# A change to a kernel

A Trainium2 kernel in Tile for eight cores. Each change is traced through the code before it is run; then its result is given, and at the end why.

## The inputs

From the reference program:

~~~python
kernel_name = 'mk_seq_preln_d1_jaxref_r8_90b794'
~~~

The reference program's inputs, by name, type and shape, before any split over the cores:

~~~text
L0_attn_x: bfloat16 [4, 1024, 128]
L0_attn_wq: bfloat16 [128, 128]
L0_attn_w_down: bfloat16 [128, 64]
L0_attn_wk_up: bfloat16 [64, 128]
L0_attn_wv_up: bfloat16 [64, 128]
L0_attn_wo: bfloat16 [128, 128]
L0_ffn_gate_w: bfloat16 [8, 128]
L0_ffn_gate_k: bfloat16 [8, 128, 512]
L0_ffn_up_k: bfloat16 [8, 128, 512]
L0_ffn_down_k: bfloat16 [8, 512, 128]
L0_ffn_sh_gate: bfloat16 [128, 256]
L0_ffn_sh_up: bfloat16 [128, 256]
L0_ffn_sh_down: bfloat16 [256, 128]
~~~

## The kernel

This version passes the check below. Parts that the changes do not touch are left out, as marked.

~~~python
import numpy as np
import ml_dtypes
from contextlib import ExitStack
from concourse import mybir, bass
BF = mybir.dt.bfloat16
F32 = mybir.dt.float32
I32 = mybir.dt.int32
ACT = mybir.ActivationFunctionType
ALU = mybir.AluOpType
AX = mybir.AxisListType
B, T, E, H, D = 4, 1024, 128, 16, 8
NE, F, FS = 8, 512, 256
EPS = 1e-5
SCALE = float(1.0 / np.sqrt(D))
SAFE = 70.0
def _guard_tabs():
    e = np.arange(128)
    hb = (e[:, None] // 8 == e[None, :] // 8).astype(np.float32)
    q, key = np.arange(128)[:, None], np.arange(256)[None, :]
    nm = np.where(key // 32 <= q // 16, 0.0, -1e30)
    return np.concatenate([hb, nm, np.ones((128, 1))], axis=1).astype(np.float32)
def input_shard_spec():
    return {"L0_attn_x": (("core_a", "core_b"), None, None)}
def _rope():
    inv = 1.0 / 10000.0 ** (np.arange(0, D, 2, dtype=np.float32) / D)
    ang = np.outer(np.arange(T, dtype=np.float32), inv)
    e = np.arange(E)
    cos = np.cos(ang)[:, (e % D) // 2].T
    sin = np.sin(ang)[:, (e % D) // 2].T * np.where(e % 2 == 0, -1.0, 1.0)[:, None]
    return np.stack([cos, sin], axis=1).astype(ml_dtypes.bfloat16)
def _consts():
    c = np.zeros((128, 320), np.float32)
    c[:, 0:128] = np.eye(128)
    key, q = np.arange(128)[:, None], np.arange(64)[None, :]
    c[:, 128:192] = (key // 32) <= (q // 16)
    c[:, 192:256] = c[:, 128:192]
    for h in range(16):
        c[8 * h:8 * h + 8, 256 + h] = 1.0
    return c.astype(ml_dtypes.bfloat16)
def kernel(tc, ins, outs):
    nc = tc.nc
    x, out = ins["L0_attn_x"], outs[0]
    wq, wd = ins["L0_attn_wq"], ins["L0_attn_w_down"]
    wk, wv, wo = ins["L0_attn_wk_up"], ins["L0_attn_wv_up"], ins["L0_attn_wo"]
    gw, gk, uk, dk = ins["L0_ffn_gate_w"], ins["L0_ffn_gate_k"], ins["L0_ffn_up_k"], ins["L0_ffn_down_k"]
    sg, su, sd = ins["L0_ffn_sh_gate"], ins["L0_ffn_sh_up"], ins["L0_ffn_sh_down"]
    ropek_d = nc.inline_tensor(_rope(), name="ropek_tab")
    cst_d = nc.inline_tensor(_consts(), name="cst_tab")
    gt_d = nc.inline_tensor(_guard_tabs(), name="guard_tab")
    id32_d = nc.inline_tensor(np.eye(128, dtype=np.float32), name="id32_tab")
    with tc.sbuf_pool(name="w", bufs=1) as W, tc.sbuf_pool(name="wk", bufs=2) as K, \
            tc.psum_pool(name="ps", bufs=1) as PS, ExitStack() as stack:
        PA = stack.enter_context(tc.psum_pool(name="pa", bufs=1))
        def ps2(name, dtype=F32, shape=None):
            return PA.tile(shape or [128, 1024], dtype, tag="s", bufs=2, name=name)
        def psp(name, dtype=F32, shape=None):
            return PA.tile(shape or [128, 512], dtype, tag="p", bufs=1, name=name)
        def pst(name, dtype=F32, shape=None):
            return PS.tile(shape or [128, 512], dtype, tag="t", bufs=1, name=name)
        epst = W.tile([128, 1], F32, name="epst")
        nc.vector.memset(epst[:], EPS)
        zt = W.tile([128, 512], BF, name="zt")
        nc.vector.memset(zt[:], 0.0)
        wsq = W.tile([128, 1], F32, name="wsq")
        s2_pe = nc.tensor.snap((nc.tensor.partition_id() & 1) * 2)
        s2_dv = nc.vector.snap((nc.vector.partition_id() & 1) * 2)
        xt = W.tile([128, 2, 4, E], BF, name="xt")
        xr = x[0].rearrange("(hh p i) e -> hh p (i e)", i=4, hh=2)
        nc.sync.dma_start(out=xt[:, 0].rearrange("p i e -> p (i e)"), in_=xr[0])
        cst = W.tile([128, 320], BF, name="cst")
        nc.scalar.dma_start(out=cst[:], in_=cst_d[:])
        wd_s = W.tile([E, 64], BF, name="wd_s")
        nc.scalar.dma_start(out=wd_s[:], in_=wd[:])
        nc.sync.dma_start(out=xt[:, 1].rearrange("p i e -> p (i e)"), in_=xr[1])
        wkv_s = W.tile([64, 2, E], BF, name="wkv_s")
        nc.sync.dma_start(out=wkv_s[:, 0], in_=wk[:])
        nc.sync.dma_start(out=wkv_s[:, 1], in_=wv[:])
        nc.scalar.activation(wsq[:], epst[:], ACT.Sqrt, bias=epst[:])
        wq2 = W.tile([E, 2, E], BF, name="wq2")
        nc.sync.dma_start(out=wq2[:, 0], in_=wq[:])
        ropek = W.tile([128, 2, T], BF, name="ropek")
        nc.sync.dma_start(out=ropek[:, :, 0:512], in_=ropek_d[:, :, 0:512])
        nc.sync.dma_start(out=ropek[:, :, 512:], in_=ropek_d[:, :, 512:])
        ropeq = ropek[:].rearrange("e a (r i) -> e a r i", i=4)
        wo_s = W.tile([E, E], BF, name="wo_s")
        nc.sync.dma_start(out=wo_s[:], in_=wo[:])
        id32 = W.tile([128, 128], F32, name="id32")
        nc.sync.dma_start(out=id32[:], in_=id32_d[:])
        gtab = W.tile([128, 385], F32, name="gtab")
        nc.sync.dma_start(out=gtab[:], in_=gt_d[:])
        gw_s = W.tile([NE, E], BF, name="gw_s")
        nc.sync.dma_start(out=gw_s[:], in_=gw[:])
        sgu_s = W.tile([E, 2, FS], BF, name="sgu_s")
        nc.sync.dma_start(out=sgu_s[:, 0], in_=sg[:])
        nc.sync.dma_start(out=sgu_s[:, 1], in_=su[:])
        sd_s = W.tile([128, 2, E], BF, name="sd_s")
        nc.sync.dma_start(out=sd_s[:], in_=sd[:].rearrange("(p c) d -> p c d", c=2))
        gk_s = W.tile([E, NE, F], BF, name="gk_s")
        uk_s = W.tile([E, NE, F], BF, name="uk_s")
        dk_s = W.tile([128, NE, 4, E], BF, name="dk_s")
        for e0 in range(0, NE, 4):
            nc.sync.dma_start(out=gk_s[:, e0:e0 + 4], in_=gk[e0:e0 + 4].rearrange("n d f -> d n f"))
            nc.sync.dma_start(out=uk_s[:, e0:e0 + 4], in_=uk[e0:e0 + 4].rearrange("n d f -> d n f"))
            nc.sync.dma_start(out=dk_s[:, e0:e0 + 4], in_=dk[e0:e0 + 4].rearrange("n (p c) d -> p n c d", c=4))
        ident = cst[:, 0:128]
        dmask = cst[:, 128:256]
        hm = W.tile([128, H], F32, name="hm")
        nc.gpsimd.tensor_copy(out=hm[:], in_=cst[:, 256:272])
        va = W.tile([128, 8, H, 9], BF, name="va")
        nc.gpsimd.memset(va[:, :, :, 8:9], 1.0)
        warm = ps2("warm")
        nc.tensor.matmul(warm[:, 0:256], lhsT=zt[:, 0:128], rhs=zt[:, bass.ds(s2_pe, 256)], start=True, stop=True)
        for m in range(2):
            nc.tensor.matmul(warm[:, 512 * m:512 * m + 512], lhsT=zt[:, 0:128], rhs=zt[:], start=True, stop=True)
        wdv = W.tile([128, 1], BF, name="wdv")
        nc.vector.tensor_copy(out=wdv[:], in_=zt[:, bass.ds(s2_dv, 1)])
        def swap_pairs(eng, dst, src):
            d3 = dst.rearrange("k (n two) -> k n two", two=2)
            s3 = src.rearrange("k (n two) -> k n two", two=2)
            for a in range(2):
                if eng is nc.scalar:
                    eng.copy(out=d3[:, :, a], in_=s3[:, :, 1 - a])
                else:
                    eng.tensor_copy(out=d3[:, :, a], in_=s3[:, :, 1 - a])
        swap_pairs(nc.gpsimd, wq2[:, 1], wq2[:, 0])
        mv = W.tile([128, 2, 4, 2], F32, name="mv")
        rs = W.tile([128, 2, 4], F32, name="rs")
        xn = W.tile([128, 2, 4, E], BF, name="xn")
        xnT = W.tile([E, 256, 4], BF, name="xnT")
        xnf = xnT[:].rearrange("e p i -> e (p i)")
        wex = W.tile([128, 1], F32, name="wex")
        st = W.tile([128, 2, 4, 6], F32, name="st")
        def bn_stats(hh, i):
            nc.vector.bn_stats(out=st[:, hh, i], in_=xt[:, hh, i])
        def bn_aggr(hh):
            for i in range(4):
                nc.vector.bn_aggr(out=mv[:, hh, i], in_=st[:, hh, i])
        nb1 = W.tile([128, 2], F32, name="nb1")
        def ln1_norm(hh, i, eng):
            rsc = rs[:, hh, i:i + 1]
            if eng is nc.scalar:
                eng.activation(xn[:, hh, i], xt[:, hh, i], ACT.Identity, scale=rsc, bias=nb1[:, i:i + 1])
            else:
                eng.tensor_scalar(out=xn[:, hh, i], in0=xt[:, hh, i], scalar1=mv[:, hh, i, 0:1], scalar2=rsc,
                                  op0=ALU.subtract, op1=ALU.mult)
        def ln1_transpose(hh, g, ps):
            pt = ps("pt", BF, [128, 1024])
            ptv = pt[:, 0:256].rearrange("e (i p) -> e i p", i=2)
            for i in range(2):
                nc.tensor.transpose(ptv[:, i], xn[:, hh, 2 * g + i], ident)
            return ptv
        def ln1_evac(hh, g, ptv, eng):
            xh = xnf[:, 512 * hh:512 * hh + 512].rearrange("e (p i) -> e p i", i=4)[:, :, 2 * g:2 * g + 2]
            if eng is nc.scalar:
                eng.copy(out=xh, in_=ptv.rearrange("e i p -> e p i"))
            else:
                eng.tensor_copy(out=xh, in_=ptv.rearrange("e i p -> e p i"))
        qm = W.tile([128, 2, H, 256], BF, name="qm")
        qT = W.tile([128, 512], BF, name="qT")
        kT = W.tile([128, T], BF, name="kT")
        def proj_q_mm(hf, ps):
            q_ps = ps("q_ps")
            for a in range(2):
                nc.tensor.matmul(q_ps[:, 256 * a:256 * a + 256], lhsT=wq2[:, a],
                                 rhs=xnT[:, 128 * hf:128 * hf + 128, bass.ds(s2_pe, 2)], start=True, stop=True)
            return q_ps
        def proj_q_mult(hf, q_ps):
            tmp = K.tile([128, 2, 256], BF, name="rtmp")
            nc.vector.tensor_tensor(out=tmp[:].rearrange("e a (r j) -> e a r j", j=2),
                                    in0=q_ps[:, 0:512].rearrange("e (a r j) -> e a r j", a=2, j=2),
                                    in1=ropeq[:, :, 128 * hf:128 * hf + 128, bass.ds(s2_dv, 2)], op=ALU.mult)
            return tmp
        def proj_q_add(hf, tmp):
            nc.vector.tensor_tensor(out=qT[:, 256 * hf:256 * hf + 256], in0=tmp[:, 0], in1=tmp[:, 1], op=ALU.add)
        def proj_q(hf, ps):
            proj_q_add(hf, proj_q_mult(hf, proj_q_mm(hf, ps)))
        def mask_q(hf, h, eng):
            dst, src, sc = qm[:, hf, h], qT[:, 256 * hf:256 * hf + 256], hm[:, h:h + 1]
            if eng is nc.scalar:
                nc.scalar.activation(dst, src, ACT.Copy, scale=sc)
            else:
                eng.tensor_scalar_mul(dst, src, sc)
        def proj_k_mm(lo, n, ps):
            k_ps = ps("k_ps")
            for a in range(2):
                nc.tensor.matmul(k_ps[:, n * a:n * a + n], lhsT=wk2[:, a], rhs=xnf[:, lo:lo + n], start=True, stop=True)
            return k_ps
        def proj_k_mult(lo, n, k_ps):
            tmp = K.tile([128, 2, n], BF, name=f"rtmp{n}")
            nc.vector.tensor_tensor(out=tmp[:], in0=k_ps[:, 0:2 * n].rearrange("e (a n) -> e a n", a=2),
                                    in1=ropek[:, :, lo:lo + n], op=ALU.mult)
            return tmp
        def proj_k_add(lo, n, tmp):
            nc.vector.tensor_tensor(out=kT[:, lo:lo + n], in0=tmp[:, 0], in1=tmp[:, 1], op=ALU.add)
        def proj_k(lo, n, ps):
            proj_k_add(lo, n, proj_k_mult(lo, n, proj_k_mm(lo, n, ps)))
        def proj_v(c, ps):
            v_ps = ps("v_ps")
            for t in (2 * c, 2 * c + 1):
                nc.tensor.matmul(v_ps[:, 128 * (t % 2):128 * (t % 2) + 128], lhsT=xnf[:, 128 * t:128 * t + 128], rhs=wvc[:],
                                 start=True, stop=True)
            nc.vector.tensor_copy(out=va[:, 2 * c:2 * c + 2, :, 0:8],
                                  in_=v_ps[:, 0:256].rearrange("k (t h d) -> k t h d", t=2, d=8))
        def emit_scores(hf, o_ps, pieces):
# ... lines 205 to 215 left out
            p_sb = K.tile([128, 2, 512], BF, name="p_sb", bufs=8)
            nc.scalar.activation(p_sb[:, :, 0:off], s_ps[:].rearrange("k (b n) -> k b n", b=2)[:, :, 0:off], ACT.Exp, scale=SCALE)
            def mask():
                dst = [(o, n) for (pair, t, o, q0, n) in locs if t >= 4 * hf]
                if dst:
# ... lines 221 to 223 left out
                    else:
                        step = dst[1][0] - dst[0][0]
                        assert all(o == step * k for k, (o, n) in enumerate(dst))
                        pd = p_sb[:].rearrange("k b (c n) -> k b c n", n=step)[:, :, 0:len(dst), 0:64]
                        md = dmask[:, 0:64]
                    sh = [128, 2, pd.shape[2], pd.shape[3]]
                    nc.vector.tensor_tensor(out=pd, in0=pd, in1=md.unsqueeze(1).unsqueeze(1).to_broadcast(sh), op=ALU.mult)
            def av():
                todo = []
                for (pair, t, o, q0, n) in locs:
                    for b in range(2):
                        for m in range(2):
                            c0 = 128 * m - q0
                            if c0 <= -128:
                                continue
                            lo = max(c0, 0)
                            todo.append((lo - c0, m, 2 * pair + b, b, o + lo, t))
                todo.sort(key=lambda z: -z[0])
                return [lambda a=a: one(*a) for a in todo]
            def one(p0, m, h, b, lo, t):
                nc.tensor.matmul(o_ps[p0:128, 144 * m + 9 * h:144 * m + 9 * h + 9], lhsT=p_sb[:, b, lo:lo + 128 - p0],
                                 rhs=va[:, t, h], start=False, stop=False, skip_group_check=True)
            return mask, av
        gT = W.tile([E, NE], F32, name="gT")
        x2bs, xcs = {}, {}
        top2 = W.tile([128, 2, 8], F32, name="top2")
        nc.gpsimd.memset(top2[:], 3e38)
        mhalf = W.tile([128, 2], F32, name="mhalf")
        nc.gpsimd.memset(mhalf[:], -0.5)
        memo = {}
        def wt(shape, dtype, name):
            if name not in memo:
                memo[name] = W.tile(shape, dtype, name=name)
            return memo[name]
        def transition(hf, o_ps, mk_y, redo=False):
            cpy = (lambda o, i: nc.scalar.copy(out=o, in_=i)) if hf else (lambda o, i: nc.vector.tensor_copy(out=o, in_=i))
            an = wt([128, 2, H, D], BF, name=f"an{hf}")
            if not redo:
                ov = o_ps[:, 0:288].rearrange("p (m h n) -> p m h n", m=2, n=9)
                rden = wt([128, 2, H], F32, name=f"rden{hf}")
                for m in range(2):
                    nc.vector.reciprocal(rden[:, m], ov[:, m, :, 8])
                for m in range(2):
                    nc.vector.tensor_tensor(out=an[:, m], in0=ov[:, m, :, 0:8], in1=rden[:, m].unsqueeze(2).to_broadcast([128, H, D]), op=ALU.mult)
            yield
            aT_ps = pst("aT_ps", BF, [128, 1024])
            for m in range(2):
# ... lines 271 to 306 left out
            for j in range(2):
                nc.tensor.transpose(x2_ps[:, 128 * j:128 * j + 128], xn2[:, j], id32[:])
            x2f = wt([E, 256], F32, name=f"x2f{hf}")
            x2b = wt([E, 256], BF, name=f"x2b{hf}")
            yield
            cpy(x2f[:], x2_ps[:, 0:256])
            cpy(x2b[:], x2_ps[:, 0:256])
            yield
            lg_ps = pst("lg_ps")
            for j in range(2):
                nc.tensor.matmul(lg_ps[:, NE * j:NE * j + NE], lhsT=x2f[:, 128 * j:128 * j + 128], rhs=gT[:], start=True, stop=True)
            lg = lg_ps[:, 0:16].rearrange("p (j n) -> p j n", j=2)
            yield
            top = wt([128, 2, 8], F32, name=f"top{hf}")
            for j in range(2):
                nc.vector.max(out=top[:, j], in_=lg[:, j])
            z = wt([128, 2, NE], F32, name=f"z{hf}")
            th = wt([128, 2, NE], F32, name=f"th{hf}")
            ex = wt([128, 2, NE], F32, name=f"ex{hf}")
            nc.vector.tensor_tensor(out=z[:], in0=top[:, :, 0:1].to_broadcast([128, 2, NE]), in1=lg, op=ALU.subtract)
            pick = wt([128, 2, NE], F32, name=f"pick{hf}")
            nc.vector.tensor_copy(out=top2[:, :, 0:2], in_=top[:, :, 0:2])
            for j in range(2):
                nc.vector.match_replace(out=pick[:, j], in_to_replace=top2[:, j], in_values=lg[:, j], imm_value=3e38)
            yield
            nc.scalar.activation(th[:], z[:], ACT.Tanh, scale=0.5)
            num = wt([128, 2, NE], F32, name=f"num{hf}")
            nc.gpsimd.tensor_scalar_add(z[:], th[:], 1.0)
            nc.gpsimd.tensor_scalar(out=num[:], in0=th[:], scalar1=-1.0, scalar2=1.0, op0=ALU.mult, op1=ALU.add)
            nc.gpsimd.tensor_scalar(out=pick[:], in0=pick[:], scalar1=1e38, scalar2=None, op0=ALU.is_ge)
            yield
            nc.vector.reciprocal(z[:], z[:])
            nc.gpsimd.tensor_tensor(out=ex[:], in0=num[:], in1=z[:], op=ALU.mult)
            nc.gpsimd.tensor_tensor(out=pick[:], in0=pick[:], in1=ex[:], op=ALU.mult)
            yield
            den = wt([128, 2], F32, name=f"den{hf}")
            nc.vector.reduce_sum(out=den[:], in_=ex[:], axis=AX.X)
            nc.vector.reciprocal(den[:], den[:])
            cw = wt([128, 2, NE], BF, name=f"cw{hf}")
            nc.gpsimd.tensor_tensor(out=cw[:], in0=pick[:], in1=den[:].unsqueeze(2).to_broadcast([128, 2, NE]), op=ALU.mult)
            xc = wt([E, NE, 256], BF, name=f"xc{hf}")
            xnb = wt([128, 2, E], BF, name=f"xnb{hf}")
            (nc.vector if redo else nc.gpsimd).tensor_copy(out=xnb[:], in_=xn2[:])
            dg = wt([128, 2, NE, 128], BF, name=f"dg{hf}")
            def diag(g, j, eng=nc.gpsimd):
                eng.tensor_tensor(out=dg[:, j, 4 * g:4 * g + 4], in0=ident.unsqueeze(1).to_broadcast([128, 4, 128]),
                                  in1=cw[:, j, 4 * g:4 * g + 4].unsqueeze(2).to_broadcast([128, 4, 128]), op=ALU.mult)
            x2bs[hf], xcs[hf] = x2b, xc
            for g in range(2):
                for j in range(1 if hf else 2):
                    diag(g, j)
            if hf:
                yield
                diag(0, 1, nc.vector)
                yield
                diag(1, 1, nc.vector)
            for n in range(0, NE, 2):
                yield
                xc_ps = pst("xc_ps")
                for n1 in range(2):
                    for j in range(2):
                        nc.tensor.matmul(xc_ps[:, 256 * n1 + 128 * j:256 * n1 + 128 * j + 128], lhsT=xnb[:, j], rhs=dg[:, j, n + n1],
                                         start=True, stop=True)
                yield
                cpy(xc[:, n:n + 2].rearrange("e n t -> e (n t)"), xc_ps[:])
        class Pair:
            def __init__(self, y_ps, ws, x2, ux, split):
                self.y, self.ws, self.x2, self.ux, self.split = y_ps, ws, x2, ux, split
                self.sl = K.tile([128, 512], BF, name="sl", bufs=3)
                self.a = K.tile([128, 512], BF, name="a", bufs=4)
            def tile(self, name):
                return PF.tile([128, 512], F32, tag="f", bufs=5, name=name)
            def mm(self, ps, k, w, rhs):
                nc.tensor.matmul(ps[:, 256 * k:256 * k + 256], lhsT=w, rhs=rhs, start=True, stop=True)
            def first(self):
                self.p0 = self.tile("f0")
                (g0, u0, _), (g1, u1, _) = self.ws
                self.mm(self.p0, 0, g0, self.x2)
                self.mm(self.p0, 1, *((u0, self.ux) if self.split else (g1, self.x2)))
            def second(self):
                self.p1 = self.tile("f1")
                (g0, u0, _), (g1, u1, _) = self.ws
                self.mm(self.p1, 0, *((g1, self.x2) if self.split else (u0, self.ux)))
                self.mm(self.p1, 1, u1, self.ux)
            def silu(self):
                if self.split:
                    for k, ps in enumerate((self.p0, self.p1)):
                        nc.scalar.activation(self.sl[:, 256 * k:256 * k + 256], ps[:, 0:256], ACT.Silu)
                else:
                    nc.scalar.activation(self.sl[:], self.p0[:], ACT.Silu)
            def mult(self):
                if self.split:
                    for k, ps in enumerate((self.p0, self.p1)):
                        c = slice(256 * k, 256 * k + 256)
                        nc.vector.tensor_tensor(out=self.a[:, c], in0=ps[:, 256:512], in1=self.sl[:, c], op=ALU.mult)
                else:
                    nc.vector.tensor_tensor(out=self.a[:], in0=self.p1[:], in1=self.sl[:], op=ALU.mult)
            def down(self, k):
                for j in range(2):
                    nc.tensor.matmul(self.y[:, 128 * j:128 * j + 128], lhsT=self.a[:, 256 * k + 128 * j:256 * k + 128 * j + 128],
                                     rhs=self.ws[k][2], start=False, stop=False, skip_group_check=True)
        sgv = sgu_s[:].rearrange("d g (p c) -> d g c p", c=2)
        gkv = gk_s[:].rearrange("d n (p c) -> d n c p", c=4)
        ukv = uk_s[:].rearrange("d n (p c) -> d n c p", c=4)
        NB = 2 + 4 * NE
        LAG = 6
        def pair(hf, p):
            x2b, xc = x2bs[hf], xcs[hf]
            if p == 0:
                return Pair(ys[hf], [(sgv[:, 0, c], sgv[:, 1, c], sd_s[:, c]) for c in range(2)], x2b[:], x2b[:], False)
            n, c0 = divmod(2 * p - 2, 4)
            ws = [(gkv[:, n, c], ukv[:, n, c], dk_s[:, n, c]) for c in (c0, c0 + 1)]
            return Pair(ys[hf], ws, x2b[:], xc[:, n], hf == 1 and 2 * p + 2 == NB)
        def ffn(hook):
            ps = []
            for i in range(2 * NB + LAG):
                p, k = divmod(i, 2)
                if p < NB:
                    if k == 0:
                        ps.append(pair(p // (NB // 2), p % (NB // 2)))
                        ps[p].first()
                    else:
                        ps[p].second()
                if k == 0 and 0 <= p - 1 < NB:
                    ps[p - 1].silu()
                if k == 1 and 0 <= p - 1 < NB:
                    ps[p - 1].mult()
                if i >= LAG:
                    ps[(i - LAG) // 2].down(k)
                if i in (NB + LAG + 2, 2 * NB + LAG - 1):
                    send(i // NB - 1, ys[i // NB - 1])
                hook(i)
        ovw = out[:].rearrange("b (hf p s j) e -> hf p b (s j e)", hf=2, p=128, s=2)
        def send(hf, y_ps):
            mine = W.tile([128, 256], BF, name=f"mine{hf}")
            every = W.tile([128, 8, 256], BF, name=f"every{hf}")
            nc.vector.tensor_copy(out=mine[:], in_=y_ps[:, 0:256])
            with tc.collective(replica_groups=[list(range(8))], shared_outs=[every[:]], sems=1) as cc:
                (recv,) = cc.sems
                cc.remote_dma_broadcast_einops(every[:], mine[:], remote_sem=recv, repeat="R p f -> S p R f")
                cc.wait_inc(recv, 16, acquire=[every[:]])
            ev = every[:].rearrange("p (b s) f -> p b (s f)", s=2)
            for b in range(2):
                eng = nc.scalar if (hf == 1 and b == 1) else nc.sync
                eng.dma_start(out=ovw[hf][:, 2 * b:2 * b + 2], in_=ev[:, 2 * b:2 * b + 2])
        def masks(hf, lo, hi, eng=nc.vector):
            if eng is nc.gpsimd:
                sh = [128, hi - lo, 256]
                eng.tensor_tensor(out=qm[:, hf, lo:hi], in0=qT[:, 256 * hf:256 * hf + 256].unsqueeze(1).to_broadcast(sh),
                                  in1=cst[:, 256 + lo:256 + hi].unsqueeze(2).to_broadcast(sh), op=ALU.mult)
                return
            for h in range(lo, hi):
                mask_q(hf, h, eng)
        MANUAL = {mybir.EngineType.PE, mybir.EngineType.DVE, mybir.EngineType.Activation}
        oB = PS.tile([128, 512], F32, tag="o", bufs=1, name="oB")
        oA = PS.tile([128, 512], F32, tag="y", bufs=1, name="oA")
        def keep_warm(n):
            for _ in range(n):
                nc.tensor.matmul(oA[:, 0:128], lhsT=zt[:, 0:128], rhs=zt[:, 0:128], start=True, stop=True, skip_group_check=True)
        with tc.manual_schedule(engines=MANUAL):
# ... lines 467 to 473 left out
            wdT = W.tile([64, E], BF, name="wdT")
            sd = W.tile([128, 2, 4], F32, name="sd")
# ... lines 476 to 481 left out
            wk2 = W.tile([E, 2, E], BF, name="wk2")
            wvc = W.tile([E, E], BF, name="wvc")
# ... lines 484 to 516 left out
        ys = {}
        def mk_y(hf, tag):
            def f():
                if hf not in ys:
                    ys[hf] = PS.tile([128, 512], F32, tag=tag, bufs=1, name=f"y{hf}")
                return ys[hf]
            return f
        mxq = W.tile([128, 1], F32, name="mxq")
        mxk = W.tile([128, 2], F32, name="mxk")
        gfl = W.tile([128, 2], F32, name="gfl")
        cnt = W.tile([1, 1], I32, name="cnt")
        def absmax(dst, src):
            nc.vector.tensor_reduce(out=dst, in_=src, axis=AX.X, op=ALU.max, apply_absolute_value=True)
        def guard_bound():
            absmax(mxk[:, 1:2], kT[:, 512:1024])
            nc.vector.tensor_tensor(out=mxk[:, 0:1], in0=mxk[:, 0:1], in1=mxk[:, 1:2], op=ALU.max)
            nc.vector.tensor_tensor(out=gfl[:, 0:1], in0=mxk[:, 0:1], in1=mxq[:], op=ALU.mult)
            yield
            b_ps = psp("b_ps")
            nc.tensor.matmul(b_ps[:, 0:1], lhsT=gtab[:, 0:128], rhs=gfl[:, 0:1], start=True, stop=True)
            nc.vector.tensor_scalar(out=gfl[:, 1:2], in0=b_ps[:, 0:1], scalar1=SCALE, scalar2=SAFE, op0=ALU.mult, op1=ALU.is_le)
            yield
            c_ps = psp("c_ps")
            nc.tensor.matmul(c_ps[0:1, 0:1], lhsT=gfl[:, 1:2], rhs=gtab[:, 384:385], start=True, stop=True)
            nc.vector.tensor_copy(out=cnt[:], in_=c_ps[0:1, 0:1])
        def safe_head(h):
            o_ps = psp("so_ps")
            sv = K.tile([128, 1024], F32, name="sv", bufs=1)
            sp = K.tile([128, 1024], BF, name="sp", bufs=1)
            pT = K.tile([128, 1024], BF, name="pT", bufs=1)
            mx = K.tile([128, 4], F32, name="smx", bufs=1)
            rd = K.tile([128, 4], F32, name="srd", bufs=1)
# ... lines 549 to 571 left out
            for u in range(2):
                nc.vector.tensor_scalar_mul(memo["an0"][:, u, bass.ds(h, 1)], ov[:, u:u + 1, 0:8], rd[:, u:u + 1])
            oav = oA[:, 0:288].rearrange("p (m h n) -> p m h n", m=2, n=9)
            for m in range(2):
                nc.vector.tensor_copy(out=oav[:, m, bass.ds(h, 1)], in_=ov[:, 2 + m:3 + m])
        engs = mybir.ALL_ENGINES
        trB = transition(0, oB, mk_y(0, "o"))
        gb = guard_bound()
        tiles = [(0, oB, [(2 * g, 0), (2 * g + 1, 0)]) for g in range(4)]
        tiles += [(0, oB, [(2 * g, 3), (2 * g, 1), (2 * g + 1, 3), (2 * g + 1, 1)]) for g in range(4)]
        tiles += [(0, oB, [(4 * g + k, 2) for k in range(4)]) for g in range(2)]
        NT0 = len(tiles)
        tiles += [(1, oA, [(p, 0), (p, 1)]) for p in range(8)] + [(1, oA, [(p, 2), (p, 3)]) for p in range(6)]
        tiles += [(1, oA, [(2 * g, 4), (2 * g + 1, 4)]) for g in range(2)]
        tiles += [(1, oA, [(2 * g, 6), (2 * g + 1, 6), (4 + g, 4)]) for g in range(4)]
        tiles += [(1, oA, [(2 * g, 7), (2 * g, 5), (2 * g + 1, 7), (2 * g + 1, 5)]) for g in range(4)]
        tiles += [(1, oA, [(p, 2), (p, 3)]) for p in range(6, 8)]
        NT = len(tiles)
        fin, avq = [], []
        stepsB = (2, 3, 3, 4, 5, 7, 9, 10, 11, 12, 13, 14, 15, 19, 20, 21, 22, 23, 24, 25, 26)
        def hook0(g):
            if g == 0:
                masks(0, 4, 8)
            if g == 1:
                masks(0, 8, 12)
                proj_k(128, 256, psp)
            if g == 2:
                proj_v(0, pst)
                proj_k(384, 128, psp)
            if g == 3:
                proj_v(1, pst)
            if g == 4:
                memo["pt0"] = ln1_transpose(1, 0, pst)
                ln1_evac(1, 0, memo["pt0"], nc.vector)
            if g == 5:
                memo["pt1"] = ln1_transpose(1, 1, psp)
                ln1_evac(1, 1, memo["pt1"], nc.vector)
            if g == 6:
                proj_q(1, psp)
                for p in (3, 5, 7):
                    masks(1, 2 * p, 2 * p + 2, nc.gpsimd)
            if g == 7:
                masks(1, 0, 2)
            if g == 8:
                masks(1, 2, 4)
            if g == 9:
                gT_ps = pst("gT_ps", BF, [128, 1024])
                nc.tensor.transpose(gT_ps[:, 0:NE], gw_s[:], ident[0:NE, 0:NE])
                nc.vector.tensor_copy(out=gT[:], in_=gT_ps[:, 0:NE])
                nc.tensor.matmul(oA[:, 0:288], lhsT=zt[:, 0:128], rhs=zt[:, 0:288], start=True, stop=False, skip_group_check=True)
# ... lines 622 to 636 left out
        with tc.manual_schedule(engines=MANUAL):
            for g in range(NT + 3):
# ... lines 639 to 644 left out
                if g >= NT:
                    nc.tensor.matmul(wps[:], lhsT=zt[:, 0:128], rhs=zt[:], start=True, stop=True)
                if 0 <= g - 3:
                    avq += fin[g - 3][1]()
                    n = len(avq) if g >= NT - 1 or g == NT0 + 2 else 10
                    for f in avq[:n]:
                        f()
                    avq = avq[n:]
                hook0(g) if g < NT0 else hook1(g - NT0)
            nok = nc.values_load(cnt[:], engines=engs, min_val=0, max_val=128)
        with tc.If(nok < 128, preferred_fallthrough_block=True):
            with tc.For_i(0, H, hint_engines=()) as h:
                safe_head(h)
            for _ in transition(0, None, mk_y(0, "o"), redo=True):
                pass
        stack.close()
        PF = stack.enter_context(tc.psum_pool(name="pf", bufs=1, reuse_waits="tile"))
        trA = transition(1, oA, mk_y(1, "y"))
        stepsA = (0, 2, 4, 6, 9, 15, 17, 18, 20, 23, 24, 26, 28, 30, 31, 32, 34, 38, 40, 46, 48, 54, 56)
        def hook(i):
            for _ in range(stepsA.count(i)):
                next(trA, None)
        with tc.manual_schedule(engines=MANUAL):
            ffn(hook)
~~~

## The check

Each version is built for the chip and then run in the instruction-level simulator with its race detector on. The run must end, and the outputs must be finite and agree with the reference within bounds. A version can fail by a data race, a semaphore race, a deadlock, NaN or inf, wrong values, a read of memory that it has not written, or a refusal by the build. The simulator fills memory that was never written with NaN and refuses most reads of bytes that still belong to an earlier tile. Tile gives a tile its slot at its first write; tiles of one tag take their slots in the order in which the code first writes them, while other ready work may be reordered; a deadlock over slots is found when the kernel is built.

## Change 1, to the kernel above

~~~diff
--- before.py
+++ after.py
@@ -13,12 +13,17 @@
 EPS = 1e-5
 SCALE = float(1.0 / np.sqrt(D))
 SAFE = 70.0
+CAP = 96
 def _guard_tabs():
     e = np.arange(128)
     hb = (e[:, None] // 8 == e[None, :] // 8).astype(np.float32)
     q, key = np.arange(128)[:, None], np.arange(256)[None, :]
     nm = np.where(key // 32 <= q // 16, 0.0, -1e30)
     return np.concatenate([hb, nm, np.ones((128, 1))], axis=1).astype(np.float32)
+def _route_tabs():
+    p, c = np.arange(128)[:, None], np.arange(128)[None, :]
+    t = np.concatenate([p <= c, np.ones((128, 128)), np.arange(1, CAP + 1)[None, :] + 0 * p], axis=1)
+    return t.astype(ml_dtypes.bfloat16)
 def input_shard_spec():
     return {"L0_attn_x": (("core_a", "core_b"), None, None)}
 def _rope():
@@ -47,6 +52,7 @@
     ropek_d = nc.inline_tensor(_rope(), name="ropek_tab")
     cst_d = nc.inline_tensor(_consts(), name="cst_tab")
     gt_d = nc.inline_tensor(_guard_tabs(), name="guard_tab")
+    rt_d = nc.inline_tensor(_route_tabs(), name="route_tab")
     id32_d = nc.inline_tensor(np.eye(128, dtype=np.float32), name="id32_tab")
     with tc.sbuf_pool(name="w", bufs=1) as W, tc.sbuf_pool(name="wk", bufs=2) as K, \
             tc.psum_pool(name="ps", bufs=1) as PS, ExitStack() as stack:
@@ -86,6 +92,9 @@
         nc.sync.dma_start(out=wo_s[:], in_=wo[:])
         id32 = W.tile([128, 128], F32, name="id32")
         nc.sync.dma_start(out=id32[:], in_=id32_d[:])
+        rtab = W.tile([128, 256 + CAP], BF, name="rtab")
+        nc.sync.dma_start(out=rtab[:], in_=rt_d[:])
+        iota = rtab[:, 256:256 + CAP]
         gtab = W.tile([128, 385], F32, name="gtab")
         nc.sync.dma_start(out=gtab[:], in_=gt_d[:])
         gw_s = W.tile([NE, E], BF, name="gw_s")
@@ -245,7 +254,11 @@
                                  rhs=va[:, t, h], start=False, stop=False, skip_group_check=True)
             return mask, av
         gT = W.tile([E, NE], F32, name="gT")
-        x2bs, xcs = {}, {}
+        x2bs = {}
+        cnt2 = W.tile([1, 2, NE], F32, name="cnt2")
+        xgs, pTs, wss, vals, xnbs, cws = {}, {}, {}, {}, {}, {}
+        cmf = W.tile([1, 1], F32, name="cmf")
+        cmax = W.tile([1, 1], I32, name="cmax")
         top2 = W.tile([128, 2, 8], F32, name="top2")
         nc.gpsimd.memset(top2[:], 3e38)
         mhalf = W.tile([128, 2], F32, name="mhalf")
@@ -325,117 +338,178 @@
             ex = wt([128, 2, NE], F32, name=f"ex{hf}")
             nc.vector.tensor_tensor(out=z[:], in0=top[:, :, 0:1].to_broadcast([128, 2, NE]), in1=lg, op=ALU.subtract)
             pick = wt([128, 2, NE], F32, name=f"pick{hf}")
+            sel = wt([128, 2, NE], BF, name=f"sel{hf}")
             nc.vector.tensor_copy(out=top2[:, :, 0:2], in_=top[:, :, 0:2])
             for j in range(2):
                 nc.vector.match_replace(out=pick[:, j], in_to_replace=top2[:, j], in_values=lg[:, j], imm_value=3e38)
-            yield
+            nc.vector.tensor_scalar(out=sel[:], in0=pick[:], scalar1=1e38, scalar2=None, op0=ALU.is_ge)
+            yield
+            pos_ps = pst("pos_ps")
+            nc.tensor.matmul(pos_ps[:, 0:NE], lhsT=rtab[:, 0:128], rhs=sel[:, 0], start=True, stop=True)
+            for j in range(2):
+                nc.tensor.matmul(pos_ps[:, NE:2 * NE], lhsT=rtab[:, 128 - 128 * j + 0:256 - 128 * j], rhs=sel[:, j],
+                                 start=(j == 0), stop=(j == 1))
+            for j in range(2):
+                nc.tensor.matmul(pos_ps[0:1, 16:16 + NE], lhsT=rtab[:, 128:129], rhs=sel[:, j], start=(j == 0), stop=(j == 1))
             nc.scalar.activation(th[:], z[:], ACT.Tanh, scale=0.5)
             num = wt([128, 2, NE], F32, name=f"num{hf}")
             nc.gpsimd.tensor_scalar_add(z[:], th[:], 1.0)
             nc.gpsimd.tensor_scalar(out=num[:], in0=th[:], scalar1=-1.0, scalar2=1.0, op0=ALU.mult, op1=ALU.add)
-            nc.gpsimd.tensor_scalar(out=pick[:], in0=pick[:], scalar1=1e38, scalar2=None, op0=ALU.is_ge)
+            val = wt([128, 2, NE], F32, name=f"val{hf}")
+            nc.vector.tensor_tensor(out=val[:], in0=pos_ps[:, 0:16].rearrange("p (j n) -> p j n", j=2), in1=sel[:], op=ALU.mult)
+            nc.vector.tensor_copy(out=cnt2[:, hf], in_=pos_ps[0:1, 16:16 + NE])
             yield
             nc.vector.reciprocal(z[:], z[:])
             nc.gpsimd.tensor_tensor(out=ex[:], in0=num[:], in1=z[:], op=ALU.mult)
-            nc.gpsimd.tensor_tensor(out=pick[:], in0=pick[:], in1=ex[:], op=ALU.mult)
+            nc.gpsimd.tensor_tensor(out=pick[:], in0=sel[:], in1=ex[:], op=ALU.mult)
             yield
             den = wt([128, 2], F32, name=f"den{hf}")
             nc.vector.reduce_sum(out=den[:], in_=ex[:], axis=AX.X)
             nc.vector.reciprocal(den[:], den[:])
             cw = wt([128, 2, NE], BF, name=f"cw{hf}")
             nc.gpsimd.tensor_tensor(out=cw[:], in0=pick[:], in1=den[:].unsqueeze(2).to_broadcast([128, 2, NE]), op=ALU.mult)
-            xc = wt([E, NE, 256], BF, name=f"xc{hf}")
             xnb = wt([128, 2, E], BF, name=f"xnb{hf}")
             (nc.vector if redo else nc.gpsimd).tensor_copy(out=xnb[:], in_=xn2[:])
-            dg = wt([128, 2, NE, 128], BF, name=f"dg{hf}")
-            def diag(g, j, eng=nc.gpsimd):
-                eng.tensor_tensor(out=dg[:, j, 4 * g:4 * g + 4], in0=ident.unsqueeze(1).to_broadcast([128, 4, 128]),
-                                  in1=cw[:, j, 4 * g:4 * g + 4].unsqueeze(2).to_broadcast([128, 4, 128]), op=ALU.mult)
-            x2bs[hf], xcs[hf] = x2b, xc
+            pm = wt([128, 2, NE, CAP], BF, name=f"pm{hf}")
+            xg = wt([E, NE, CAP], BF, name=f"xg{hf}")
+            pT = wt([CAP, NE, 256], BF, name=f"pT{hf}")
+            ws = wt([CAP, NE], F32, name=f"ws{hf}")
+            def onehot(j, lo, hi, eng):
+                for n in range(lo, hi):
+                    eng.tensor_scalar(out=pm[:, j, n], in0=iota, scalar1=val[:, j, n:n + 1], scalar2=None, op0=ALU.is_equal)
+            def gather(g):
+                xg_ps = pst("xg_ps")
+                for j in range(2):
+                    nc.tensor.matmul(xg_ps[:, 0:4 * CAP], lhsT=xnb[:, j], rhs=pm[:, j, 4 * g:4 * g + 4].rearrange("p n s -> p (n s)"),
+                                     start=(j == 0), stop=(j == 1))
+                return xg_ps
+            x2bs[hf], xgs[hf], pTs[hf], wss[hf], vals[hf], xnbs[hf], cws[hf] = x2b, xg, pT, ws, val, xnb, cw
+            if hf:
+                nc.vector.reduce_max(out=cmf[:], in_=cnt2[:].rearrange("o h n -> o (h n)"), axis=AX.X)
+                nc.vector.tensor_copy(out=cmax[:], in_=cmf[:])
             for g in range(2):
-                for j in range(1 if hf else 2):
-                    diag(g, j)
-            if hf:
+                for j in range(2):
+                    onehot(j, 4 * g, 4 * g + 2, nc.gpsimd)
+                    onehot(j, 4 * g + 2, 4 * g + 4, nc.vector)
                 yield
-                diag(0, 1, nc.vector)
+                xg_ps = gather(g)
                 yield
-                diag(1, 1, nc.vector)
-            for n in range(0, NE, 2):
+                cpy(xg[:, 4 * g:4 * g + 4].rearrange("e n s -> e (n s)"), xg_ps[:, 0:4 * CAP])
                 yield
-                xc_ps = pst("xc_ps")
-                for n1 in range(2):
+            ws_ps = pst("ws_ps")
+            for n in range(NE):
+                for j in range(2):
+                    nc.tensor.matmul(ws_ps[0:CAP, n:n + 1], lhsT=pm[:, j, n], rhs=cw[:, j, n:n + 1], start=(j == 0), stop=(j == 1))
+            yield
+            nc.vector.tensor_copy(out=ws[:], in_=ws_ps[0:CAP, 0:NE])
+            yield
+            for g in range(4):
+                pT_ps = pst("pT_ps", BF, [128, 1024])
+                for n in range(2):
                     for j in range(2):
-                        nc.tensor.matmul(xc_ps[:, 256 * n1 + 128 * j:256 * n1 + 128 * j + 128], lhsT=xnb[:, j], rhs=dg[:, j, n + n1],
-                                         start=True, stop=True)
+                        nc.tensor.transpose(pT_ps[0:CAP, 256 * n + 128 * j:256 * n + 128 * j + 128], pm[:, j, 2 * g + n], ident)
                 yield
-                cpy(xc[:, n:n + 2].rearrange("e n t -> e (n t)"), xc_ps[:])
-        class Pair:
-            def __init__(self, y_ps, ws, x2, ux, split):
-                self.y, self.ws, self.x2, self.ux, self.split = y_ps, ws, x2, ux, split
-                self.sl = K.tile([128, 512], BF, name="sl", bufs=3)
-                self.a = K.tile([128, 512], BF, name="a", bufs=4)
-            def tile(self, name):
-                return PF.tile([128, 512], F32, tag="f", bufs=5, name=name)
-            def mm(self, ps, k, w, rhs):
-                nc.tensor.matmul(ps[:, 256 * k:256 * k + 256], lhsT=w, rhs=rhs, start=True, stop=True)
-            def first(self):
-                self.p0 = self.tile("f0")
-                (g0, u0, _), (g1, u1, _) = self.ws
-                self.mm(self.p0, 0, g0, self.x2)
-                self.mm(self.p0, 1, *((u0, self.ux) if self.split else (g1, self.x2)))
-            def second(self):
-                self.p1 = self.tile("f1")
-                (g0, u0, _), (g1, u1, _) = self.ws
-                self.mm(self.p1, 0, *((g1, self.x2) if self.split else (u0, self.ux)))
-                self.mm(self.p1, 1, u1, self.ux)
-            def silu(self):
-                if self.split:
-                    for k, ps in enumerate((self.p0, self.p1)):
-                        nc.scalar.activation(self.sl[:, 256 * k:256 * k + 256], ps[:, 0:256], ACT.Silu)
-                else:
-                    nc.scalar.activation(self.sl[:], self.p0[:], ACT.Silu)
-            def mult(self):
-                if self.split:
-                    for k, ps in enumerate((self.p0, self.p1)):
-                        c = slice(256 * k, 256 * k + 256)
-                        nc.vector.tensor_tensor(out=self.a[:, c], in0=ps[:, 256:512], in1=self.sl[:, c], op=ALU.mult)
-                else:
-                    nc.vector.tensor_tensor(out=self.a[:], in0=self.p1[:], in1=self.sl[:], op=ALU.mult)
-            def down(self, k):
-                for j in range(2):
-                    nc.tensor.matmul(self.y[:, 128 * j:128 * j + 128], lhsT=self.a[:, 256 * k + 128 * j:256 * k + 128 * j + 128],
-                                     rhs=self.ws[k][2], start=False, stop=False, skip_group_check=True)
+                cpy(pT[:, 2 * g:2 * g + 2].rearrange("s n t -> s (n t)"), pT_ps[0:CAP, 0:512])
+                yield
         sgv = sgu_s[:].rearrange("d g (p c) -> d g c p", c=2)
         gkv = gk_s[:].rearrange("d n (p c) -> d n c p", c=4)
         ukv = uk_s[:].rearrange("d n (p c) -> d n c p", c=4)
-        NB = 2 + 4 * NE
-        LAG = 6
-        def pair(hf, p):
-            x2b, xc = x2bs[hf], xcs[hf]
-            if p == 0:
-                return Pair(ys[hf], [(sgv[:, 0, c], sgv[:, 1, c], sd_s[:, c]) for c in range(2)], x2b[:], x2b[:], False)
-            n, c0 = divmod(2 * p - 2, 4)
-            ws = [(gkv[:, n, c], ukv[:, n, c], dk_s[:, n, c]) for c in (c0, c0 + 1)]
-            return Pair(ys[hf], ws, x2b[:], xc[:, n], hf == 1 and 2 * p + 2 == NB)
-        def ffn(hook):
-            ps = []
-            for i in range(2 * NB + LAG):
-                p, k = divmod(i, 2)
-                if p < NB:
-                    if k == 0:
-                        ps.append(pair(p // (NB // 2), p % (NB // 2)))
-                        ps[p].first()
+        class Unit:
+            def __init__(self, hf, n):
+                self.hf, self.n, self.y = hf, n, ys[hf]
+                self.w = 512 if n < 0 else 4 * CAP
+                self.sl = K.tile([128, 512], BF, name="sl", bufs=3)
+                self.a = K.tile([128, 512], BF, name="a", bufs=3)
+            def up(self, k):
+                ps = PF.tile([128, 512], F32, tag="f", bufs=4, name=f"f{k}")
+                if k == 0:
+                    self.p0 = ps
+                else:
+                    self.p1 = ps
+                for c in range(2 if self.n < 0 else 4):
+                    if self.n < 0:
+                        o, w, rhs = ps[:, 256 * c:256 * c + 256], sgv[:, k, c], x2bs[self.hf][:]
                     else:
-                        ps[p].second()
-                if k == 0 and 0 <= p - 1 < NB:
-                    ps[p - 1].silu()
-                if k == 1 and 0 <= p - 1 < NB:
-                    ps[p - 1].mult()
-                if i >= LAG:
-                    ps[(i - LAG) // 2].down(k)
-                if i in (NB + LAG + 2, 2 * NB + LAG - 1):
-                    send(i // NB - 1, ys[i // NB - 1])
-                hook(i)
+                        o, w, rhs = ps[:, CAP * c:CAP * c + CAP], (gkv, ukv)[k][:, self.n, c], xgs[self.hf][:, self.n]
+                    nc.tensor.matmul(o, lhsT=w, rhs=rhs, start=True, stop=True)
+            def silu(self):
+                nc.scalar.activation(self.sl[:, 0:self.w], self.p0[:, 0:self.w], ACT.Silu)
+            def mult(self):
+                nc.vector.tensor_tensor(out=self.a[:, 0:self.w], in0=self.p1[:, 0:self.w], in1=self.sl[:, 0:self.w], op=ALU.mult)
+            def down(self, k):
+                if self.n < 0:
+                    for j in range(2):
+                        nc.tensor.matmul(self.y[:, 128 * j:128 * j + 128], lhsT=self.a[:, 256 * k + 128 * j:256 * k + 128 * j + 128],
+                                         rhs=sd_s[:, k], start=False, stop=False, skip_group_check=True)
+                    return
+                self.yo = yo[0:CAP, 128 * (self.n % 4):128 * (self.n % 4) + 128]
+                for c in (2 * k, 2 * k + 1):
+                    nc.tensor.matmul(self.yo, lhsT=self.a[:, CAP * c:CAP * c + CAP], rhs=dk_s[:, self.n, c],
+                                     start=(c == 0), stop=(c == 3), skip_group_check=True)
+            def evac(self):
+                if self.n >= 0:
+                    self.yw = K.tile([CAP, 128], BF, name="yw", bufs=3)
+                    nc.scalar.activation(self.yw[:], self.yo, ACT.Copy, scale=wss[self.hf][:, self.n:self.n + 1])
+            def combine(self):
+                if self.n >= 0:
+                    for j in range(2):
+                        nc.tensor.matmul(self.y[:, 128 * j:128 * j + 128], lhsT=pTs[self.hf][:, self.n, 128 * j:128 * j + 128],
+                                         rhs=self.yw[:], start=False, stop=False, skip_group_check=True)
+        LAG = 4
+        units = []
+        NU = 9
+        def ffn_step(i):
+            p, k = divmod(i, 2)
+            def at(d):
+                q = (i - d) // 2
+                return units[q] if (i - d) % 2 == 0 and 0 <= q < len(units) else None
+            if p < 2 * NU:
+                if k == 0:
+                    units.append(Unit(p // NU, p % NU if p % NU < NE else -1))
+                units[p].up(k)
+            for d, f in ((1, "silu"), (2, "mult"), (LAG, 0), (LAG + 1, 1), (LAG + 1, "evac"), (LAG + 3, "combine")):
+                u = at(d)
+                if u is not None:
+                    u.down(f) if isinstance(f, int) else getattr(u, f)()
+        def overflow(hf, r, n):
+            vs = K.tile([128, 2, 1], F32, name="ovs", bufs=1)
+            p2 = K.tile([128, 2, CAP], BF, name="op2", bufs=1)
+            x2 = K.tile([E, CAP], BF, name="ox2", bufs=1)
+            sl = K.tile([128, 4, CAP], BF, name="osl", bufs=1)
+            a = K.tile([128, 4, CAP], BF, name="oa", bufs=1)
+            t2 = K.tile([CAP, 256], BF, name="ot2", bufs=1)
+            w2 = K.tile([CAP, 1], F32, name="ow2", bufs=1)
+            yw = K.tile([CAP, 128], BF, name="oyw", bufs=1)
+            nc.vector.tensor_scalar_add(vs[:], vals[hf][:, :, bass.ds(n, 1)], -float(CAP * r))
+            for j in range(2):
+                nc.vector.tensor_scalar(out=p2[:, j], in0=iota, scalar1=vs[:, j], scalar2=None, op0=ALU.is_equal)
+            ps = pst("ov_x")
+            for j in range(2):
+                nc.tensor.matmul(ps[:, 0:CAP], lhsT=xnbs[hf][:, j], rhs=p2[:, j], start=(j == 0), stop=(j == 1))
+            nc.vector.tensor_copy(out=x2[:], in_=ps[:, 0:CAP])
+            for k, wv in enumerate((gkv, ukv)):
+                ps = pst(f"ov_f{k}")
+                for c in range(4):
+                    nc.tensor.matmul(ps[:, CAP * c:CAP * c + CAP], lhsT=wv[:, bass.ds(n, 1), c], rhs=x2[:], start=True, stop=True)
+                pv = ps[:, 0:4 * CAP].rearrange("p (c s) -> p c s", c=4)
+                if k == 0:
+                    nc.scalar.activation(sl[:], pv, ACT.Silu)
+                else:
+                    nc.vector.tensor_tensor(out=a[:], in0=pv, in1=sl[:], op=ALU.mult)
+            ps = pst("ov_t")
+            for j in range(2):
+                nc.tensor.matmul(ps[0:CAP, 128 * j:128 * j + 128], lhsT=p2[:, j], rhs=ident, start=True, stop=True)
+            for j in range(2):
+                nc.tensor.matmul(ps[0:CAP, 256:257], lhsT=p2[:, j], rhs=cws[hf][:, j, bass.ds(n, 1)], start=(j == 0), stop=(j == 1))
+            nc.vector.tensor_copy(out=t2[:], in_=ps[0:CAP, 0:256])
+            nc.vector.tensor_copy(out=w2[:], in_=ps[0:CAP, 256:257])
+            ps = pst("ov_y")
+            for c in range(4):
+                nc.tensor.matmul(ps[0:CAP, 0:128], lhsT=a[:, c], rhs=dk_s[:, bass.ds(n, 1), c], start=(c == 0), stop=(c == 3))
+            nc.vector.tensor_scalar_mul(yw[:], ps[0:CAP, 0:128], w2[:])
+            for j in range(2):
+                nc.tensor.matmul(ys[hf][:, 128 * j:128 * j + 128], lhsT=t2[:, 128 * j:128 * j + 128], rhs=yw[:],
+                                 start=False, stop=False, skip_group_check=True)
         ovw = out[:].rearrange("b (hf p s j) e -> hf p b (s j e)", hf=2, p=128, s=2)
         def send(hf, y_ps):
             mine = W.tile([128, 256], BF, name=f"mine{hf}")
@@ -588,7 +662,7 @@
         tiles += [(1, oA, [(p, 2), (p, 3)]) for p in range(6, 8)]
         NT = len(tiles)
         fin, avq = [], []
-        stepsB = (2, 3, 3, 4, 5, 7, 9, 10, 11, 12, 13, 14, 15, 19, 20, 21, 22, 23, 24, 25, 26)
+        stepsB = (2, 3, 3, 4, 5, 7, 9, 10, 11, 12, 13, 14, 15, 15, 16, 17, 18, 18, 19, 20, 20, 21, 21, 22, 22, 23, 23, 24, 24, 25, 26)
         def hook0(g):
             if g == 0:
                 masks(0, 4, 8)
@@ -659,10 +733,28 @@
                 pass
         stack.close()
         PF = stack.enter_context(tc.psum_pool(name="pf", bufs=1, reuse_waits="tile"))
+        yo = PF.tile([128, 512], F32, tag="yo", bufs=1, name="yo")
         trA = transition(1, oA, mk_y(1, "y"))
-        stepsA = (0, 2, 4, 6, 9, 15, 17, 18, 20, 23, 24, 26, 28, 30, 31, 32, 34, 38, 40, 46, 48, 54, 56)
+        IF = 2 * NU
+        NI = 4 * NU + LAG + 4
+        stepsA = (0, 1, 2, 3, 4, 5, 6, 7, 8, 9, 10, 11, 12, 13, 14, 15, 16, 17, 18, 19, 20, 21, 22, 23, 24, 25, 26, 27, 28, 29, 30)
         def hook(i):
             for _ in range(stepsA.count(i)):
                 next(trA, None)
         with tc.manual_schedule(engines=MANUAL):
-            ffn(hook)
+            for i in range(IF):
+                hook(i)
+                ffn_step(i)
+            nov = nc.values_load(cmax[:], engines=engs, min_val=0, max_val=256)
+        with tc.If(nov > CAP, preferred_fallthrough_block=True):
+            with tc.For_i(0, NE, hint_engines=()) as n:
+                for hf in range(2):
+                    for r in range(1, -(-256 // CAP)):
+                        overflow(hf, r, n)
+        with tc.manual_schedule(engines=MANUAL):
+            for i in range(IF, NI):
+                hook(i)
+                ffn_step(i)
+                if i == IF + LAG + 4:
+                    send(0, ys[0])
+            send(1, ys[1])
~~~

### Trace

1. The diff, hunk by hunk.
- `CAP = 96`, `_route_tabs()`, `rt_d` and `rtab` [128, 352] BF with the view `iota`.
- `xcs` goes; `cnt2`, `cmf`, `cmax` and the dictionaries `xgs, pTs, wss, vals, xnbs, cws` come.
- `transition` gains `sel`, `pos_ps` (tag "t"), `val`, `pm`, `xg`, `pT`, `ws`, `xg_ps`, `ws_ps`, `pT_ps`; it loses `dg`, `xc` and `diag`.
- `Pair` becomes `Unit`: PF tag "f" goes from 5 to 4 slots, plus `yo`; "a" has 3 slots, "yw" has 3.
- `overflow` is new, with K tiles at bufs=1 and tag "t" in PSUM.
- `stepsB` and `stepsA` are lengthened.
- The tail becomes two manual schedules, the first ending with `values_load(cmax)`, and a `tc.If` holding a `For_i` between them.

2. Table shapes. The concatenation is 128 + 128 + 96 = 352 columns, equal to `256 + CAP`. `p <= c` used as lhsT gives, at output row c, the sum of `sel[p]` over p <= c, an inclusive 1-based rank. `iota` is 1..96, exact in bf16. For the second half, `128 - 128 * j + 0:256 - 128 * j` is 128:256 (ones) at j=0 and 0:128 (triangle) at j=1, so its rank continues from the first half's count. An unselected token has `val` 0 and matches no slot.

3. PSUM groups in `pos_ps`. Three groups go into one bank, at columns 0:8, 8:16 and 16:24. By the Trainium skill's PSUM page, a first matmul clears the written-bits of its whole bank in the quadrants touched, so interleaved open groups would lose partial sums. Does any group stay open while another starts? Each runs j=0 then j=1 before the next begins, and MATMULs complete in program order. Clearing bits leaves finished data alone. The same holds for `ws_ps`, where each n closes before n+1.

4. Yields. Lines 271 to 306 are left out, so their yield count U is not printed. The printed new yields for either half are 1 (after `an`), 6 from `x2f` through `ex`, then 3 per g for two g, 2 for `ws`, and 2 per g for four g: 1+6+6+2+8 = 23 plus U, so 24+U calls finish it. The old hf=0 generator had 1+6+8 = 15 plus U with 21 calls; the old hf=1 had 17 plus U with 23. Both are exact at U = 5. New need: 29 calls. `stepsA` has 31 entries, and `stepsB` counts to 31 with largest entry 26. NT is 36 and NT0 is 10, so `hook1` is reached with arguments up to 28. The surplus calls in `stepsA` meet `next(trA, None)`.

5. Is `xgs[1]` there when hf=1 starts? With U = 5, call index k runs at i = k. Index 12 runs the `den` segment, sets `xgs[1]` and writes `cmax`. Index 13 gathers g=0 and 14 copies it; 16 and 17 do g=1. Unit(1,0) is built at p=9, i=18, and `hook(i)` runs before `ffn_step(i)`. `wss[1]` is copied at index 19 and first read by `evac` at i = 18+5 = 23. `pT` g=0 is copied at index 21 and combined at i = 25; g=3 is copied at 27 and its last read, n=7 (p=16), is at i = 39. A shift of two in U would still hold.

6. `cmax` before its load. `cnt2[:, 0]` is written in trB and `cnt2[:, 1]` at index 10; `reduce_max` follows at 12, and `values_load` comes after i=17. All 16 values have a writer before the read. Counts are at most 256, matching `max_val=256`.

7. Pipeline by hand, with p = 0: `up(0)` at i=0, `up(1)` and `silu` at 1, `mult` at 2, `down(0)` at 4, `down(1)` then `evac` at 5, `combine` at 7. The "f" slots have four; p=2 takes the first again at i=4, after `silu` at 1 and `mult` at 2 have read p=0's tiles. "a" is rewritten by p=3 at i=8, after `down(1)` at 5. "yw" is rewritten at i=11, after 7. Every slot wait therefore points to an earlier instruction in program order, so no cycle closes. At i=17, p=8 (n = -1) has just done `up(1)`. The last unit, p=17, ends at i=39, and NI = 44.

8. `yo` is one bank shared by four column slices. Does unit n+1's `start` break unit n? Unit n's c=0..3 finish at 2p+5 and n+1 starts at 2p+6, so no group is open. ACT reads unit n's slice while PE may write n+1 in the same bank, a collision on silicon if unordered. Both accesses are to the tile `yo`, and Tile serializes same-bank pairs of two engines within a tensor. This closes through dependency tracking rather than the address split.

9. PSUM space: PF has 4 + 1 = 5 banks; PS has "t", "o" and "y", 3 banks. The total is 8, as before.

10. Tag "t" has one slot. In trA nothing else in the printed tail takes it: units use PF, and `overflow` runs after i=17, when index 17 has already copied `xg_ps`. Could the If meet an unread "t" tile? At U = 5 the open segment boundary is just after that copy, so none is live. In trB, `hook1` is left out; whether it takes a "t" tile between `xg_ps`'s write and its copy cannot be read. Entries up to the first 15 are unchanged, and only the later cadence changes.

11. `overflow` arithmetic. r = 1, 2 subtracts 96 and 192, covering ranks 97..288. `ps[:, 0:4 * CAP]` is 384 fp32, under 512. `wv[:, bass.ds(n, 1), c]` is [128, 1, 128], read as 128 stationary columns. `dk_s[:, bass.ds(n, 1), c]` has the same form as moving operand; `proj_q_mm` already uses a multi-dimensional moving operand with a register offset. The stationary form is the less familiar one, though nothing printed forbids it. It adds into `ys` with `start=False` while units are unfinished; sums commute and no printed matmul restarts `ys`. Its initial write lies in left-out lines, early in the generator.

12. Operand legality. GpSimd touches only `iota`, `val`, `pm`, `sel`, `ex` and `pick`, all SBUF. `pT_ps` is bf16 written by transposes with an even contiguous run of 128 columns. `nc.scalar.activation(..., ACT.Copy, scale=...)` with a [96,1] pointer matches the form in `mask_q`. `pm[:, j, 2*g+n]` is [128,96], transposed to 96 partitions, and the slice is `0:CAP`.

13. Values. The old code scaled the up input by `cw`; the new one scales the expert output by the same `cw`, gathered through the one-hot. Up is linear, so the result is the same apart from bf16 rounding. Gate input was `x2b`, now the gather of `xnb`; both round `xn2` to bf16.

14. Sends. The last hf=0 adds are p=7's `combine` at i=21 and p=8's `down(1)` at i=21; `send(0, ys[0])` is at i=26. `send(1, ys[1])` follows the loop. The Vector copy depends on those matmuls through `ys`, and `mine`/`every` and the receive semaphore keep their form.

15. SBUF per partition. Out: `xc` and `dg`, 16384 bytes for both halves, and one 1 KiB "a" slot. In: `pm` 6144, `xg` 3072, `pT` 8192, `rtab` 704, and about 4 KiB of small and overflow tiles. Growth is about 4.6 KiB, and the tiles printed lie far below 208 KiB.

16. Weighing. No printed line gives a fault. The riskiest new access is hf=1's read of `xg` at i=18, closed by the copy at call 17 and `hook(i)` running first. Behind it stand `yo`'s shared bank and the accumulating matmuls in the If, both ordered through tile dependencies. The remaining doubt is the hidden `hook1` use of tag "t" and the dynamic stationary operand. The forecast is a pass.

Verdict before the run: it passes the check (chance of passing: 77 in 100).

### Result

The version passed the check.

## Why change 1 passed

A near version read memory that it had not written, or went out of bounds:

~~~text
concourse.bass_interp.WorkerFailure: Worker process crashed during simulation: 1 (exit code 1), 2 (exit code 1), 3 (exit code 1), 4 (exit code 1), 5 (exit code 1), 6 (exit code 1), 7 (exit code 1), 8 (exit code 1)
Worker 1 raised RuntimeError: Attempt to read data for sbuf tensor ws1_1587 (id: 166) accessed memory that's uninitialized
(The other workers' errors are in this exception's `raised`, and on stderr.)
~~~

From that version to this one:

~~~diff
--- before.py
+++ after.py
@@ -397,4 +397,11 @@
                 cpy(xg[:, 4 * g:4 * g + 4].rearrange("e n s -> e (n s)"), xg_ps[:, 0:4 * CAP])
                 yield
+            ws_ps = pst("ws_ps")
+            for n in range(NE):
+                for j in range(2):
+                    nc.tensor.matmul(ws_ps[0:CAP, n:n + 1], lhsT=pm[:, j, n], rhs=cw[:, j, n:n + 1], start=(j == 0), stop=(j == 1))
+            yield
+            nc.vector.tensor_copy(out=ws[:], in_=ws_ps[0:CAP, 0:NE])
+            yield
             for g in range(4):
                 pT_ps = pst("pT_ps", BF, [128, 1024])
@@ -405,10 +412,4 @@
                 cpy(pT[:, 2 * g:2 * g + 2].rearrange("s n t -> s (n t)"), pT_ps[0:CAP, 0:512])
                 yield
-            ws_ps = pst("ws_ps")
-            for n in range(NE):
-                for j in range(2):
-                    nc.tensor.matmul(ws_ps[0:CAP, n:n + 1], lhsT=pm[:, j, n], rhs=cw[:, j, n:n + 1], start=(j == 0), stop=(j == 1))
-            yield
-            nc.vector.tensor_copy(out=ws[:], in_=ws_ps[0:CAP, 0:NE])
         sgv = sgu_s[:].rearrange("d g (p c) -> d g c p", c=2)
         gkv = gk_s[:].rearrange("d n (p c) -> d n c p", c=4)
~~~

The narrowest new hand-off is between the hf=1 generator and the units. `hook(i)` takes one step per `i`, while `ffn_step(i)` reads on a fixed clock. Unit(1, 0) is p=9: `up(0)` at i=18, `evac` five steps later at i=23, `combine` at i=25. `evac` reads `wss[self.hf][:, self.n:self.n + 1]` as its scale.

Taking five yields in the left-out lines, as the old schedule lengths fit, `nc.vector.tensor_copy(out=ws[:], in_=ws_ps[0:CAP, 0:NE])` runs at call 19, four before its read. The first `pT` copy is at call 21, also four before its read.

In the near version the `ws` block stands after the four `pT` rounds. Its matmuls fall in call 26 and the copy in call 27, so the `evac` at i=23 is traced before any write of `ws1`. The message names `ws1_1587` as uninitialized. `ws0` escapes because trB writes it before the tail begins. Moving the block ahead of `for g in range(4):` keeps this right. The deciding rule comes from the message and the check: a scale operand's read of never-written memory is refused, and a write traced later cannot serve an earlier read.

The trace in hindsight. The forecast was right. Step 5 decided it: it set `wss[1]` copied at call 19 against `evac` at i=23, the very margin the near version lost. Step 12 is false in "GpSimd touches only `iota`, `val`, `pm`, `sel`, `ex` and `pick`": the code also gives it `th`, `z`, `num`, `den`, `cw`, and, outside the redo, `xnb` and `xn2` for both halves; all are SBUF tiles, so its legality finding stands. Step 3 is false in "Each runs j=0 then j=1": the group at columns 0:8 of `pos_ps` is one matmul, on `sel[:, 0]` alone; no group is open when the next starts, so its conclusion holds. Step 16 is false in "closed by the copy at call 17": the read at i=18 is of expert 0, whose half of `xg` is copied at call 14; call 17 copies experts 4 to 7, first read at i=26. Steps 4, 5, 6 and 10 rested on U = 5, inferred from the old schedule lengths because those lines are left out; step 11 guessed where `ys` is first written. The pass settles for the build the dynamic stationary operand and the `hook1` doubt about tag "t". Whether the overflow arm was executed is not shown by the result. No chip run is shown.

To carry over. When a generator is stepped by one schedule and its tiles are read by a pipeline on another, compute for each tile the step of its write and of its first read, including late small operands such as a scale vector.
